# A change to a kernel

A Trainium2 kernel in Tile. Each change is traced through the code before it is run; then its result is given, and at the end why.

## The kernel

This version passes the check below. Lines that stand in the diff are not repeated here, as marked.

~~~python
from contextlib import ExitStack
# ... lines 2 to 14 stand in the diff
KD = D // P
E = 8
# ... lines 17 to 24 stand in the diff
    tc: tile.TileContext,
    x: bass.AP,
    adj: bass.AP,
    gnn_w: list,
    gnn_a: list,
    router: list,
    w1: list,
    b1: list,
    w2: list,
    b2: list,
    bg: bass.AP,
    gbias: bass.AP,
# ... lines 37 to 84 stand in the diff
                nc.tensor.transpose(
                    pt[:, k * P : (k + 1) * P], gw[l][:, k, o * P : (o + 1) * P], ident
                )
            nc.vector.tensor_copy(wt[:, o, :], pt)
        for k in range(KD):
            pa = ps_c.tile([P, 2], F32, tag="c", name=f"pa{l}_{k}")
            for o in range(KD):
                nc.tensor.matmul(
                    pa,
                    lhsT=wt[:, o, k * P : (k + 1) * P],
                    rhs=av[:, o, :],
# ... lines 96 to 206 stand in the diff
                    lhsT=xt[:, k, t * P : (t + 1) * P],
                    rhs=gw[l][:, k, :],
                    start=(k == 0),
                    stop=(k == KD - 1),
                )
            if t % 2 == 0:
# ... lines 213 to 253 stand in the diff
                nc.tensor.matmul(
                    po[:, j, :],
                    lhsT=pT[:, 2 * h + j, :],
                    rhs=wh[:, 2 * h + j, 0:D],
# ... lines 258 to 276 stand in the diff
                nc.tensor.matmul(
                    pl[:, t, :],
                    lhsT=tT[:, k, t * P : (t + 1) * P],
                    rhs=rw[l][:, k, :],
                    start=(k == 0),
                    stop=(k == KD - 1),
                )
# ... lines 284 to 409 stand in the diff
    from concourse.bass_utils import run_bass_kernel_spmd as _run
    a = {n: _np.ascontiguousarray(v) for n, v in inputs.items()}
    def laid(v):
        return _np.ascontiguousarray(v)
    def scores(v):
        return laid(v.reshape(2, KD, P).transpose(2, 1, 0))
    def hidden(v):
        return laid(v.reshape(E, -1, P).transpose(2, 0, 1))
    nc = _bacc.Bacc("TRN2", target_bir_lowering=False, num_devices=1)
    arrays = {}
    def given(name, v):
        arrays[f"in_{name}_dram"] = v
        return nc.dram_tensor(
            f"in_{name}_dram", v.shape, mybir.dt.from_np(v.dtype), kind="ExternalInput"
        ).ap()
    n, g, d = a["x"].shape
    args = [
        given("x", a["x"].reshape(n * g, d)),
        given("adj", a["adj"].reshape(n * g, g)),
        [given(f"gnn_w{l}", a[f"L{l}_gnn_W"]) for l in range(2)],
        [given(f"gnn_a{l}", scores(a[f"L{l}_gnn_a"])) for l in range(2)],
        [given("router0", laid(a["L0_ffn_router_w"].T)), given("router1", a["L1_ffn_Wg"])],
        [given("w1_0", a["L0_ffn_w1"]), given("w1_1", a["L1_ffn_W1"])],
        [given("b1_0", hidden(a["L0_ffn_b1"])), given("b1_1", hidden(a["L1_ffn_b1"]))],
        [given("w2_0", a["L0_ffn_w2"]), given("w2_1", a["L1_ffn_W2"])],
        [given("b2_0", a["L0_ffn_b2"]), given("b2_1", a["L1_ffn_b2"])],
        given("bg", a["L1_ffn_bg"]),
        given("bias", a["L1_ffn_bias"]),
    ]
    out = nc.dram_tensor("out_dram", (n * g, d), F32, kind="ExternalOutput").ap()
    with tile.TileContext(nc) as tc:
        adj_ffn_kernel(tc, *args, out)
    r = _run(nc, [arrays], core_ids=[0])
    return r.results[0]["out_dram"].reshape(n, g, d)
~~~

## The check

Each version is built for the chip and then run in the instruction-level simulator with its race detector on. The run must end, and the outputs must be finite and agree with the reference within bounds. A version can fail by a data race, a semaphore race, a deadlock, NaN or inf, wrong values, a read of memory that it has not written, or a refusal by the build. The simulator fills memory that was never written with NaN and refuses most reads of bytes that still belong to an earlier tile. Tile gives a tile its slot at its first write; tiles of one tag take their slots in the order in which the code first writes them, while other ready work may be reordered; a deadlock over slots is found when the kernel is built.

## Change 1, to the kernel above

~~~diff
--- before.py
+++ after.py
@@ -2,13 +2,14 @@
 import concourse.bass as bass
 import concourse.tile as tile
 from concourse import mybir
-from concourse.masks import make_identity
+from concourse.masks import make_identity, make_upper_triangular
 from concourse._compat import with_exitstack
 F32 = mybir.dt.float32
 I32 = mybir.dt.int32
 AF = mybir.ActivationFunctionType
 ALU = mybir.AluOpType
 AX = mybir.AxisListType
+SP = mybir.EngineType.SP
 P = 128
 NG = 64
 D = 256
@@ -17,8 +18,13 @@
 TT = 4
 TB = TT * P
 NEG_BIG = 9000000000000000.0
+POS_BIG = 1e38
 LN_EPS = 1e-5
 ALPHA = 0.2
+SL = 256
+ST = SL // P
+ROW = D + 4
+META = D
 @with_exitstack
 def adj_ffn_kernel(
     ctx: ExitStack,
@@ -37,48 +43,86 @@
     out: bass.AP,
 ):
     nc = tc.nc
-    NB = x.shape[0] // TB
+    N = x.shape[0]
+    NT = N // P
+    NB = N // TB
+    CAP = N + SL
+    NS = 2 * N // SL + E - 1
+    DUMP = 2 * N
     HC = [w.shape[2] // P for w in w1]
+    O2 = [KD * h * P for h in HC]
+    OB2 = [o + h * D for o, h in zip(O2, HC)]
+    OB1 = [o + D for o in OB2]
+    WC = [o + h for o, h in zip(OB1, HC)]
     const = ctx.enter_context(tc.tile_pool(name="const", bufs=1))
-    xpool = ctx.enter_context(tc.tile_pool(name="xpool", bufs=4))
-    mpool = ctx.enter_context(tc.tile_pool(name="mpool", bufs=3))
     work = ctx.enter_context(tc.tile_pool(name="work", bufs=2))
     small = ctx.enter_context(tc.tile_pool(name="small", bufs=2))
-    hpool = ctx.enter_context(tc.tile_pool(name="hpool", bufs=2))
-    ps_c = ctx.enter_context(tc.tile_pool(name="ps_c", bufs=3, space=bass.MemoryType.PSUM))
-    ps_h = ctx.enter_context(tc.tile_pool(name="ps_h", bufs=3, space=bass.MemoryType.PSUM))
-    ps_y = ctx.enter_context(tc.tile_pool(name="ps_y", bufs=2, space=bass.MemoryType.PSUM))
+    slot = ctx.enter_context(tc.tile_pool(name="slot", bufs=2))
+    ps_c = ctx.enter_context(tc.tile_pool(name="ps_c", bufs=4, space=bass.MemoryType.PSUM))
+    ps_s = ctx.enter_context(tc.tile_pool(name="ps_s", bufs=1, space=bass.MemoryType.PSUM))
     x_t = x.rearrange("(b t p) d -> b p t d", t=TT, p=P)
     adj_t = adj.rearrange("(b t p) j -> b p t j", t=TT, p=P)
     out_t = out.rearrange("(b t p) d -> b p t d", t=TT, p=P)
-    def load_block(b):
-        xb = xpool.tile([P, TT, D], F32, tag="xb", name=f"xb_{b}")
-        nc.sync.dma_start(out=xb, in_=x_t[b])
-        ai = work.tile([P, TT, NG], I32, tag="adj", name=f"adj_{b}")
-        nc.sync.dma_start(out=ai, in_=adj_t[b])
-        return xb, ai
-    first = load_block(0)
+    def dram(name, shape):
+        return nc.dram_tensor(name, shape, F32, kind="Internal").ap()
+    lists = [dram(f"lists{l}", (E * CAP + E * SL, ROW)) for l in range(2)]
+    res = [dram(f"res{l}", (2 * N + SL, D)) for l in range(2)]
+    xres = [dram(f"xres{l}", (N, D)) for l in range(2)]
+    wcat = [dram(f"wcat{l}", (E, P, WC[l])) for l in range(2)]
+    res_t = [r[0 : 2 * N, :].rearrange("(b t p k) d -> b p t (k d)", t=TT, p=P, k=2) for r in res]
+    xres_t = [r.rearrange("(b t p) d -> b p t d", t=TT, p=P) for r in xres]
     ident = const.tile([P, P], F32, name="ident")
     make_identity(nc, ident)
-    eps = const.tile([P, 1], F32, name="eps")
-    nc.gpsimd.memset(eps, LN_EPS)
+    imod = const.tile([P, NG], F32, name="imod")
+    nc.gpsimd.tensor_tensor(imod, ident[:, 0:NG], ident[:, NG : 2 * NG], ALU.add)
+    same = const.tile([P, P], F32, name="same")
+    nc.gpsimd.memset(same, 0.0)
+    for g in range(2):
+        r = slice(g * NG, (g + 1) * NG)
+        nc.gpsimd.memset(same[r, r], 1.0)
+    before = const.tile([P, P], F32, name="before")
+    make_upper_triangular(nc, before, 1.0, diag=False)
+    ones = const.tile([P, P], F32, name="ones")
+    nc.gpsimd.memset(ones, 1.0)
+    nhalf = const.tile([P, TT], F32, name="nhalf")
+    nc.gpsimd.memset(nhalf, -0.5)
     order = const.tile([P, E], F32, name="order")
+    eidx = const.tile([P, E], F32, name="eidx")
+    start = const.tile([P, E], F32, name="start")
+    upto = const.tile([P, E, E], F32, name="upto")
+    nc.gpsimd.memset(upto, 0.0)
     for e in range(E):
         nc.gpsimd.memset(order[:, e : e + 1], float(E - e))
-    p_bd = [const.tile([P, TT, P], F32, name=f"p_bd{i}") for i in range(2)]
-    for t in p_bd:
+        nc.gpsimd.memset(eidx[:, e : e + 1], float(e))
+        nc.gpsimd.memset(start[:, e : e + 1], float(e * CAP))
+        nc.gpsimd.memset(upto[:, e, 0 : e + 1], 1.0)
+    def counted(name, shape, pattern, base, mult):
+        ti = const.tile(shape, I32, name=f"{name}_i")
+        nc.gpsimd.iota(ti, pattern=pattern, base=base, channel_multiplier=mult)
+        t = const.tile(shape, F32, name=name)
+        nc.vector.tensor_copy(t, ti)
+        return t
+    token2 = counted("token2", [P, NT], [[2 * P, NT]], 0, 2)
+    steps = counted("steps", [P, N // SL], [[SL, N // SL]], 0, 0)
+    snum = counted("snum", [P, NS], [[1, NS]], 0, 0)
+    pad = const.tile([P, ST, ROW], F32, name="pad")
+    nc.gpsimd.memset(pad, 0.0)
+    padm = counted("padm", [P, ST], [[P, ST]], DUMP - 1, 1)
+    nc.vector.tensor_copy(pad[:, :, META : META + 1], padm.unsqueeze(2))
+    nc.gpsimd.memset(pad[:, :, META + 1 : META + 2], -1.0)
+    padrow = counted("padrow", [P, ST], [[P, ST]], 0, 1)
+    pT_bd = [const.tile([P, TT, P], F32, name=f"pT_bd{i}") for i in range(2)]
+    for t in pT_bd:
         nc.gpsimd.memset(t, 0.0)
     gw = []
-    ga2 = []
     for l in range(2):
-        gw.append(const.tile([P, KD, D + 1], F32, name=f"gw{l}"))
-        ga2.append(const.tile([P, KD, P], F32, name=f"ga2_{l}"))
+        gw.append(const.tile([P, KD, D + 2], F32, name=f"gw{l}"))
         av = const.tile([P, KD, 2], F32, name=f"av{l}")
         nc.sync.dma_start(
             out=gw[l][:, :, 0:D], in_=gnn_w[l].rearrange("(k p) f -> p k f", p=P)
         )
         nc.sync.dma_start(out=av, in_=gnn_a[l])
-        wt = work.tile([P, KD, D], F32, tag="wh", name=f"wt{l}", bufs=1)
+        wt = work.tile([P, KD, D], F32, tag="xt", name=f"wt{l}")
         for o in range(KD):
             pt = ps_c.tile([P, D], F32, tag="c", name=f"pwt{l}_{o}")
             for k in range(KD):
@@ -96,111 +140,85 @@
                     start=(o == 0),
                     stop=(o == KD - 1),
                 )
-            wa = const.tile([P, 2], F32, name=f"wa{l}_{k}")
-            nc.vector.tensor_copy(wa, pa)
-            nc.vector.tensor_copy(gw[l][:, k, D : D + 1], wa[:, 0:1])
-            nc.vector.tensor_copy(ga2[l][:, k, :], wa[:, 1:2].to_broadcast([P, P]))
-    rw, b1s, b2s, w1s, w2s = [], [], [], [], []
+            nc.vector.tensor_copy(gw[l][:, k, D : D + 2], pa)
+    rw = []
     for l in range(2):
         t = const.tile([P, KD, E], F32, name=f"rw{l}")
-        nc.gpsimd.dma_start(out=t, in_=router[l].rearrange("(k p) e -> p k e", p=P))
+        nc.sync.dma_start(out=t, in_=router[l].rearrange("(k p) e -> p k e", p=P))
         rw.append(t)
-        t = const.tile([E, D], F32, name=f"b2_{l}")
-        nc.gpsimd.dma_start(out=t, in_=b2[l])
-        b2s.append(t)
-        t = const.tile([P, E, HC[l]], F32, name=f"b1_{l}")
-        nc.gpsimd.dma_start(out=t, in_=b1[l])
-        b1s.append(t)
-        w1s.append([])
-        w2s.append([])
+    gb2 = const.tile([P, 2, E], F32, name="gb2")
+    nc.sync.dma_start(out=gb2[:, 0, :], in_=bg.partition_broadcast(P))
+    nc.sync.dma_start(out=gb2[:, 1, :], in_=gbias.partition_broadcast(P))
+    def gather_weights(l):
+        q = nc.scalar
         for e in range(E):
-            t = const.tile([P, KD, HC[l] * P], F32, name=f"w1_{l}_{e}")
-            nc.gpsimd.dma_start(out=t, in_=w1[l][e].rearrange("(k p) f -> p k f", p=P))
-            w1s[l].append(t)
-            t = const.tile([P, HC[l], D], F32, name=f"w2_{l}_{e}")
-            nc.gpsimd.dma_start(out=t, in_=w2[l][e].rearrange("(k p) f -> p k f", p=P))
-            w2s[l].append(t)
-    gate_bias = const.tile([P, 2, E], F32, name="gate_bias")
-    nc.gpsimd.dma_start(out=gate_bias[:, 0, :], in_=bg.partition_broadcast(P))
-    nc.gpsimd.dma_start(out=gate_bias[:, 1, :], in_=gbias.partition_broadcast(P))
-    def mask_of(b, ai):
-        m = mpool.tile([P, TT, NG], F32, tag="m", name=f"m_{b}")
-        nc.vector.tensor_scalar(m, ai, 0.0, None, ALU.is_gt)
-        neg = mpool.tile([P, TT, NG], F32, tag="neg", name=f"neg_{b}")
-        nc.vector.tensor_scalar(neg, m, 1.0, NEG_BIG, ALU.subtract, ALU.mult)
-        return m, neg
-    def layernorm(xb, tag, name):
+            q.dma_start(
+                out=wcat[l][e, :, 0 : O2[l]].rearrange("p (k f) -> p k f", k=KD),
+                in_=w1[l][e].rearrange("(k p) f -> p k f", p=P),
+            )
+            q.dma_start(
+                out=wcat[l][e, :, O2[l] : OB2[l]].rearrange("p (k f) -> p k f", k=HC[l]),
+                in_=w2[l][e].rearrange("(k p) f -> p k f", p=P),
+            )
+        tb = work.tile([P, E, D], F32, tag="b2", name=f"tb{l}", bufs=1)
+        q.dma_start(
+            out=tb,
+            in_=b2[l].rearrange("e d -> (e d)").partition_broadcast(P).rearrange(
+                "p (e d) -> p e d", e=E
+            ),
+        )
+        if l == 0:
+            nc.vector.tensor_scalar(tb, tb, -1.0, None, ALU.add)
+        q.dma_start(out=wcat[l][:, :, OB2[l] : OB1[l]].rearrange("e p d -> p e d"), in_=tb)
+        t1 = work.tile([P, E, HC[l]], F32, tag="b1", name=f"t1_{l}")
+        q.dma_start(out=t1, in_=b1[l])
+        with nc.allow_non_contiguous_dma(reason="a few words of bias"):
+            q.dma_start(out=wcat[l][:, :, OB1[l] : WC[l]].rearrange("e p f -> p e f"), in_=t1)
+    def mask_of(b):
+        ai = work.tile([P, TT, NG], I32, tag="adj", name=f"adj_{b}")
+        nc.sync.dma_start(out=ai, in_=adj_t[b])
+        m = work.tile([P, TT, NG], F32, tag="cap", name=f"cap_{b}")
+        nc.gpsimd.tensor_scalar(m, ai, 0.0, POS_BIG, ALU.is_gt, ALU.mult)
+        nc.gpsimd.tensor_scalar(m, m, NEG_BIG, None, ALU.subtract)
+        return m
+    def layernorm(xb, outs, name):
         st = small.tile([P, TT, 6], F32, tag="st", name=f"st_{name}")
         mv = small.tile([P, TT, 2], F32, tag="mv", name=f"mv_{name}")
         for t in range(TT):
             nc.vector.bn_stats(st[:, t, :], xb[:, t, :])
             nc.vector.bn_aggr(mv[:, t, :], st[:, t, :])
-        sd = small.tile([P, TT], F32, tag="sd", name=f"sd_{name}")
-        nc.scalar.activation(sd, mv[:, :, 1], AF.Sqrt, bias=eps)
+        ve = small.tile([P, TT], F32, tag="ve", name=f"ve_{name}")
+        nc.vector.tensor_scalar(ve, mv[:, :, 1], LN_EPS, None, ALU.add)
         rs = small.tile([P, TT], F32, tag="rs", name=f"rs_{name}")
-        nc.vector.reciprocal(rs, sd)
-        xn = work.tile([P, TT, D], F32, tag=tag, name=f"xn_{name}", bufs=1)
-        for t in range(TT):
-            nc.vector.tensor_scalar(
-                xn[:, t, :],
-                xb[:, t, :],
-                mv[:, t, 0:1],
-                rs[:, t : t + 1],
-                ALU.subtract,
-                ALU.mult,
-            )
-        return xn
-    def transposed(xn, tag, name, bufs=1):
-        xt = work.tile([P, KD, TB], F32, tag=tag, name=f"xt_{name}", bufs=bufs)
+        nc.gpsimd.tensor_tensor(rs, ve, nhalf, ALU.pow)
+        nb = small.tile([P, TT], F32, tag="nb", name=f"nb_{name}")
+        nc.vector.scalar_tensor_tensor(nb, mv[:, :, 0], -1.0, rs, ALU.mult, ALU.mult)
+        for t in range(TT):
+            nc.scalar.activation(
+                outs(t), xb[:, t, :], AF.Identity, bias=nb[:, t : t + 1], scale=rs[:, t : t + 1]
+            )
+    def transposed(src, tag, name):
+        xt = work.tile([P, KD, TB], F32, tag=tag, name=f"xt_{name}")
         for k in range(KD):
             pt = ps_c.tile([P, TB], F32, tag="c", name=f"pt_{name}_{k}")
             for t in range(TT):
                 nc.tensor.transpose(
-                    pt[:, t * P : (t + 1) * P], xn[:, t, k * P : (k + 1) * P], ident
+                    pt[:, t * P : (t + 1) * P], src[:, t, k * P : (k + 1) * P], ident
                 )
             if k % 2 == 0:
                 nc.vector.tensor_copy(xt[:, k, :], pt)
             else:
                 nc.scalar.copy(xt[:, k, :], pt)
         return xt
-    def largest(lg, name):
-        mx = small.tile([P, TT], F32, tag="mx", name=f"mx_{name}", bufs=4)
-        nc.vector.tensor_reduce(mx, lg, AX.X, ALU.max)
-        eq = small.tile([P, TT, E], F32, tag="eq", name=f"eq_{name}")
-        nc.vector.tensor_tensor(
-            eq, lg, mx.unsqueeze(2).to_broadcast([P, TT, E]), ALU.is_equal
-        )
-        nc.vector.tensor_tensor(
-            eq, eq, order.unsqueeze(1).to_broadcast([P, TT, E]), ALU.mult
-        )
-        mo = small.tile([P, TT], F32, tag="mo", name=f"mo_{name}")
-        nc.vector.tensor_reduce(mo, eq, AX.X, ALU.max)
-        oh = small.tile([P, TT, E], F32, tag="oh", name=f"oh_{name}", bufs=4)
-        nc.vector.tensor_tensor(
-            oh, eq, mo.unsqueeze(2).to_broadcast([P, TT, E]), ALU.is_equal
-        )
-        return mx, oh
-    def attend(l, b, xb, mask):
+    def attend(l, b, xb, xs):
         name = f"g{l}_{b}"
-        m, neg = mask
-        xn = layernorm(xb, "xn", name)
-        yield
+        m = mask_of(b)
+        xn = work.tile([P, TT, D], F32, tag="xn", name=f"xn_{name}")
+        layernorm(xs, lambda t: xn[:, t, :], name)
         xt = transposed(xn, "xt", name)
-        yield
-        ps2 = ps_c.tile([P, TT, P], F32, tag="c", name=f"ps2_{name}")
-        for k in range(KD):
-            nc.tensor.matmul(
-                ps2.rearrange("p t j -> p (t j)"),
-                lhsT=ga2[l][:, k, :],
-                rhs=xt[:, k, :],
-                start=(k == 0),
-                stop=(k == KD - 1),
-            )
-        s2 = work.tile([P, TT, P], F32, tag="s2", name=f"s2_{name}")
-        nc.scalar.copy(s2, ps2)
-        wh = work.tile([P, TT, D + 1], F32, tag="wh", name=f"wh_{name}", bufs=1)
-        for t in range(TT):
-            pw = ps_c.tile([P, D + 1], F32, tag="c", name=f"pw_{name}_{t}")
+        wh = work.tile([P, TT, D + 2], F32, tag="wh", name=f"wh_{name}")
+        for t in range(TT):
+            pw = ps_c.tile([P, D + 2], F32, tag="c", name=f"pw_{name}_{t}")
             for k in range(KD):
                 nc.tensor.matmul(
                     pw,
@@ -213,41 +231,46 @@
                 nc.vector.tensor_copy(wh[:, t, :], pw)
             else:
                 nc.scalar.copy(wh[:, t, :], pw)
-            if t % 2 == 1:
-                yield
+        sm2 = work.tile([P, TT, NG], F32, tag="sm2", name=f"sm2_{name}")
+        nc.gpsimd.tensor_tensor(
+            sm2,
+            imod.unsqueeze(1).to_broadcast([P, TT, NG]),
+            wh[:, :, D + 1 : D + 2].to_broadcast([P, TT, NG]),
+            ALU.mult,
+        )
+        pe = ps_c.tile([P, TT, NG], F32, tag="c", name=f"pe_{name}")
+        nc.tensor.matmul(pe, lhsT=same, rhs=sm2, start=True, stop=False)
+        nc.tensor.matmul(
+            pe,
+            lhsT=ident,
+            rhs=wh[:, :, D : D + 1].to_broadcast([P, TT, NG]),
+            start=False,
+            stop=True,
+        )
         ee = work.tile([P, TT, NG], F32, tag="ee", name=f"ee_{name}")
-        for g in range(2):
-            r = slice(g * NG, (g + 1) * NG)
-            nc.vector.tensor_tensor(
-                ee[r], s2[r, :, r], wh[r, :, D : D + 1].to_broadcast([NG, TT, NG]), ALU.add
-            )
         if l == 1:
+            nc.scalar.copy(ee, pe)
             nc.vector.scalar_tensor_tensor(ee, ee, ALPHA, ee, ALU.mult, ALU.max)
-        nc.vector.tensor_tensor(ee, ee, m, ALU.mult)
-        nc.vector.tensor_tensor(ee, ee, neg, ALU.add)
+            nc.vector.tensor_tensor(ee, ee, m, ALU.min)
+        else:
+            nc.vector.tensor_tensor(ee, pe, m, ALU.min)
         mx = small.tile([P, TT], F32, tag="emx", name=f"emx_{name}")
-        nc.vector.tensor_reduce(mx, ee, AX.X, ALU.max)
-        nc.vector.tensor_tensor(
-            ee, ee, mx.unsqueeze(2).to_broadcast([P, TT, NG]), ALU.subtract
-        )
-        nc.scalar.activation(ee, ee, AF.Exp)
+        nc.vector.tensor_reduce(mx, ee, AX.X, ALU.max, negate=True)
         sm = small.tile([P, TT], F32, tag="esm", name=f"esm_{name}")
-        nc.vector.tensor_reduce(sm, ee, AX.X, ALU.add)
-        nc.vector.reciprocal(sm, sm)
-        pb = p_bd[l]
-        for g in range(2):
-            r = slice(g * NG, (g + 1) * NG)
-            nc.vector.tensor_tensor(
-                pb[r, :, r], ee[r], sm[r].unsqueeze(2).to_broadcast([NG, TT, NG]), ALU.mult
-            )
-        yield
-        yield
-        pp = ps_c.tile([P, TT, P], F32, tag="c", name=f"pp_{name}")
-        for t in range(TT):
-            nc.tensor.transpose(pp[:, t, :], pb[:, t, :], ident)
-        pT = work.tile([P, TT, P], F32, tag="s2", name=f"pT_{name}")
-        nc.vector.tensor_copy(pT, pp)
-        yield
+        for t in range(TT):
+            nc.scalar.activation(
+                ee[:, t, :], ee[:, t, :], AF.Exp, bias=mx[:, t : t + 1],
+                accum_out=sm[:, t : t + 1],
+            )
+        rc = small.tile([P, TT], F32, tag="erc", name=f"erc_{name}")
+        nc.vector.reciprocal(rc, sm)
+        nc.vector.tensor_tensor(ee, ee, rc.unsqueeze(2).to_broadcast([P, TT, NG]), ALU.mult)
+        pp = ps_c.tile([NG, TT, P], F32, tag="c", name=f"pp_{name}")
+        for t in range(TT):
+            nc.tensor.transpose(pp[:, t, :], ee[:, t, :], ident)
+        pT = pT_bd[b % 2]
+        nc.vector.tensor_copy(pT[0:NG, :, 0:NG], pp[:, :, 0:NG])
+        nc.scalar.copy(pT[NG:P, :, NG:P], pp[:, :, NG:P])
         for h in range(TT // 2):
             po = ps_c.tile([P, 2, D], F32, tag="c", name=f"po_{name}_{h}")
             for j in range(2):
@@ -258,19 +281,41 @@
                     start=True,
                     stop=True,
                 )
-            xh = xb[:, 2 * h : 2 * h + 2, :]
+            r = slice(2 * h, 2 * h + 2)
             ex = work.tile([P, 2, D], F32, tag="ex", name=f"ex_{name}_{h}")
-            nc.vector.tensor_scalar(ex, po, 0.0, None, ALU.min)
-            nc.vector.scalar_tensor_tensor(xh, po, 0.0, xh, ALU.max, ALU.add)
-            nc.scalar.activation(ex, ex, AF.Exp)
-            nc.vector.scalar_tensor_tensor(xh, ex, -1.0, xh, ALU.add, ALU.add)
-        yield
-    def route(l, b, xb, got):
+            nc.scalar.activation(ex, po, AF.Exp)
+            nc.vector.scalar_tensor_tensor(xb[:, r, :], po, 0.0, xs[:, r, :], ALU.max, ALU.add)
+            nc.vector.scalar_tensor_tensor(
+                xb[:, r, :], ex, 1.0, xb[:, r, :], ALU.min, ALU.add
+            )
+    def largest(lg, name):
+        mx = small.tile([P, TT], F32, tag="mx", name=f"mx_{name}", bufs=4)
+        nc.vector.tensor_reduce(mx, lg, AX.X, ALU.max)
+        eq = small.tile([P, TT, E], F32, tag="eq", name=f"eq_{name}")
+        nc.vector.tensor_tensor(
+            eq, lg, mx.unsqueeze(2).to_broadcast([P, TT, E]), ALU.is_equal
+        )
+        nc.vector.tensor_tensor(
+            eq, eq, order.unsqueeze(1).to_broadcast([P, TT, E]), ALU.mult
+        )
+        mo = small.tile([P, TT], F32, tag="mo", name=f"mo_{name}", bufs=4)
+        nc.vector.tensor_reduce(mo, eq, AX.X, ALU.max)
+        oh = small.tile([P, TT, E], F32, tag="oh", name=f"oh_{name}", bufs=4)
+        nc.vector.tensor_tensor(
+            oh, eq, mo.unsqueeze(2).to_broadcast([P, TT, E]), ALU.is_equal
+        )
+        return mx, mo, oh
+    cs = [const.tile([P, NT, 2], F32, name=f"cs{l}") for l in range(2)]
+    base = [start, start]
+    scatters = {}
+    def unordered(group, ins, keep=()):
+        tc.declare_no_dep(ins.ins, group=group, reason="rows of different tokens")
+        tc.add_to_no_dep_group(group, ins.ins)
+    def route(l, b, xb):
         name = f"r{l}_{b}"
-        tn = layernorm(xb, "xn", name)
-        yield
-        tT = transposed(tn, f"tT{l}", name, bufs=2)
-        yield
+        tn = work.tile([P, TT, ROW], F32, tag="tn", name=f"tn_{name}")
+        layernorm(xb, lambda t: tn[:, t, 0:D], name)
+        tT = transposed(tn, "tT", name)
         pl = ps_c.tile([P, TT, E], F32, tag="c", name=f"pl_{name}")
         for t in range(TT):
             for k in range(KD):
@@ -284,126 +329,237 @@
         lg = small.tile([P, TT, E], F32, tag="lg", name=f"lg_{name}")
         if l == 0:
             nc.vector.tensor_copy(lg, pl)
+            nc.gpsimd.tensor_tensor(xb, xb, tn[:, :, 0:D], ALU.add)
         else:
-            nc.vector.tensor_tensor(
-                lg, pl, gate_bias[:, 0:1, :].to_broadcast([P, TT, E]), ALU.add
-            )
-            nc.vector.tensor_tensor(
-                lg, lg, gate_bias[:, 1:2, :].to_broadcast([P, TT, E]), ALU.add
-            )
-        m1, oh1 = largest(lg, f"{name}a")
+            nc.vector.tensor_tensor(lg, pl, gb2[:, 0:1, :].to_broadcast([P, TT, E]), ALU.add)
+            nc.vector.tensor_tensor(lg, lg, gb2[:, 1:2, :].to_broadcast([P, TT, E]), ALU.add)
+        nc.sync.dma_start(out=xres_t[l][b], in_=xb)
+        m1, o1, oh1 = largest(lg, f"{name}a")
         l2 = small.tile([P, TT, E], F32, tag="l2", name=f"l2_{name}")
         nc.vector.scalar_tensor_tensor(l2, oh1, -1e30, lg, ALU.mult, ALU.add)
-        m2, oh2 = largest(l2, f"{name}b")
+        m2, o2, oh2 = largest(l2, f"{name}b")
+        mm = small.tile([P, TT, E], F32, tag="mm", name=f"mm_{name}")
+        nc.vector.tensor_tensor(mm, oh1, oh2, ALU.add)
+        pn = ps_c.tile([P, 2, TT * E], F32, tag="c", name=f"pn_{name}")
+        mf = mm.rearrange("p t e -> p (t e)")
+        nc.tensor.matmul(pn[:, 0, :], lhsT=before, rhs=mf, start=True, stop=True)
+        nc.tensor.matmul(pn[:, 1, :], lhsT=ones, rhs=mf, start=True, stop=True)
+        at = small.tile([P, TT + 1, E], F32, tag="at", name=f"at_{name}")
+        nc.vector.tensor_copy(at[:, 0, :], base[l])
+        for t in range(TT):
+            nc.vector.tensor_tensor(
+                at[:, t + 1, :], at[:, t, :], pn[:, 1, t * E : (t + 1) * E], ALU.add
+            )
+        base[l] = at[:, TT, :]
+        ps = small.tile([P, TT, E], F32, tag="ps", name=f"ps_{name}")
+        nc.vector.tensor_tensor(
+            ps, pn[:, 0, :].rearrange("p (t e) -> p t e", e=E), at[:, 0:TT, :], ALU.add
+        )
+        pos = small.tile([P, 2, TT], F32, tag="pos", name=f"pos_{name}")
+        for k, oh in enumerate((oh1, oh2)):
+            nc.vector.tensor_tensor(oh, oh, ps, ALU.mult)
+            nc.vector.tensor_reduce(pos[:, k, :], oh, AX.X, ALU.add)
+        ix = small.tile([P, 2, TT], I32, tag="ix", name=f"ix_{name}")
+        nc.vector.tensor_copy(ix, pos)
+        r = slice(b * TT, (b + 1) * TT)
+        nc.vector.tensor_copy(tn[:, :, META : META + 1], token2[:, r].unsqueeze(2))
+        nc.vector.tensor_scalar(
+            tn[:, :, META + 1 : META + 2], o1.unsqueeze(2), -1.0, float(E), ALU.mult, ALU.add
+        )
+        for t in range(TT):
+            for k in range(2):
+                ins = nc.gpsimd.indirect_dma_start(
+                    out=lists[l],
+                    out_offset=bass.IndirectOffsetOnAxis(ap=ix[:, k, t : t + 1], axis=0),
+                    in_=tn[:, t, :],
+                    in_offset=None,
+                )
+                unordered(f"lists{l}", ins)
         q = small.tile([P, TT], F32, tag="q", name=f"q_{name}")
         nc.vector.tensor_tensor(q, m2, m1, ALU.subtract)
         nc.scalar.activation(q, q, AF.Exp)
         c1 = small.tile([P, TT], F32, tag="c1", name=f"c1_{name}")
         nc.vector.tensor_scalar(c1, q, 1.0, None, ALU.add)
         nc.vector.reciprocal(c1, c1)
-        nc.vector.tensor_tensor(q, q, c1, ALU.mult)
-        cb = small.tile([P, TT, E], F32, tag=f"cb{l}", name=f"cb_{name}")
-        nc.vector.tensor_tensor(
-            cb, oh1, c1.unsqueeze(2).to_broadcast([P, TT, E]), ALU.mult
-        )
-        nc.vector.tensor_tensor(
-            oh2, oh2, q.unsqueeze(2).to_broadcast([P, TT, E]), ALU.mult
-        )
-        nc.vector.tensor_tensor(cb, cb, oh2, ALU.add)
-        if l == 0:
-            nc.vector.tensor_tensor(xb, xb, tn, ALU.add)
-        yield
-        yield
-        pc = ps_c.tile([E, TT, P], F32, tag="c", name=f"pc_{name}")
-        for t in range(TT):
-            nc.tensor.transpose(pc[:, t, :], cb[:, t, :], ident)
-        cT = work.tile([E, TT, P], F32, tag="cT", name=f"cT_{name}")
-        nc.vector.tensor_copy(cT, pc)
-        yield
-        for h in range(TT // 2):
-            pb = ps_c.tile([P, 2, D], F32, tag="c", name=f"pb_{name}_{h}")
+        nc.vector.tensor_copy(cs[l][:, r, 0:1], c1.unsqueeze(2))
+        nc.vector.tensor_tensor(cs[l][:, r, 1:2], q.unsqueeze(2), c1.unsqueeze(2), ALU.mult)
+    def plan(l):
+        b = base[l]
+        for h in range(ST):
+            pr = small.tile([P, E], F32, tag="pr", name=f"pr{l}_{h}")
+            nc.vector.tensor_tensor(
+                pr, b, padrow[:, h : h + 1].to_broadcast([P, E]), ALU.add
+            )
+            pi = small.tile([P, E], I32, tag="pi", name=f"pi{l}_{h}")
+            nc.vector.tensor_copy(pi, pr)
+            for e in range(E):
+                ins = nc.gpsimd.indirect_dma_start(
+                    out=lists[l],
+                    out_offset=bass.IndirectOffsetOnAxis(ap=pi[:, e : e + 1], axis=0),
+                    in_=pad[:, h, :],
+                    in_offset=None,
+                )
+                unordered(f"lists{l}", ins)
+        n = small.tile([P, E], F32, tag="n", name=f"n{l}")
+        nc.vector.tensor_tensor(n, b, start, ALU.subtract)
+        K = N // SL
+        gt = work.tile([P, E, K], F32, tag="gt", name=f"gt{l}", bufs=1)
+        nc.vector.tensor_tensor(
+            gt,
+            n.unsqueeze(2).to_broadcast([P, E, K]),
+            steps.unsqueeze(1).to_broadcast([P, E, K]),
+            ALU.is_gt,
+        )
+        ns = small.tile([P, E], F32, tag="ns", name=f"ns{l}")
+        nc.vector.tensor_reduce(ns, gt, AX.X, ALU.add)
+        cu = small.tile([P, E, E], F32, tag="cu", name=f"cu{l}")
+        nc.vector.tensor_tensor(cu, upto, ns.unsqueeze(1).to_broadcast([P, E, E]), ALU.mult)
+        cum = small.tile([P, E], F32, tag="cum", name=f"cum{l}")
+        nc.vector.tensor_reduce(cum, cu, AX.X, ALU.add)
+        ge = work.tile([P, NS, E], F32, tag="ge", name=f"ge{l}", bufs=1)
+        nc.vector.tensor_tensor(
+            ge,
+            cum.unsqueeze(1).to_broadcast([P, NS, E]),
+            snum.unsqueeze(2).to_broadcast([P, NS, E]),
+            ALU.is_le,
+        )
+        es = const.tile([P, NS], F32, name=f"es{l}")
+        nc.vector.tensor_reduce(es, ge, AX.X, ALU.add)
+        nc.vector.tensor_tensor(ge, ge, ns.unsqueeze(1).to_broadcast([P, NS, E]), ALU.mult)
+        us = small.tile([P, NS], F32, tag="us", name=f"us{l}")
+        nc.vector.tensor_reduce(us, ge, AX.X, ALU.add)
+        nc.vector.tensor_tensor(us, snum, us, ALU.subtract)
+        un = small.tile([P, NS], F32, tag="un", name=f"un{l}")
+        nc.vector.scalar_tensor_tensor(un, es, float(CAP // SL), us, ALU.mult, ALU.add)
+        tab = const.tile([P, 2, NS], I32, name=f"tab{l}")
+        nc.vector.tensor_copy(tab[:, 0, :], un)
+        nc.vector.tensor_scalar(tab[:, 1, :], es, float(E - 1), None, ALU.min)
+        return es, tab
+    def run_slot(l, s, es, tab):
+        name = f"s{l}_{s}"
+        func = AF.Gelu if l == 0 else AF.Relu
+        u = nc.values_load(
+            tab[0:1, 0, s : s + 1], engines=[SP], min_val=0, max_val=(E * CAP + E * SL) // SL - 1,
+            skip_runtime_bounds_check_because="the plan's units are within the lists",
+        )
+        e = nc.values_load(
+            tab[0:1, 1, s : s + 1], engines=[SP], min_val=0, max_val=E - 1,
+            skip_runtime_bounds_check_because="the plan's experts are below E",
+        )
+        wc = slot.tile([P, WC[l]], F32, tag="wc", name=f"wc_{name}", bufs=3)
+        nc.sync.dma_start(
+            out=wc, in_=wcat[l][bass.ds(e, 1), :, :].rearrange("o p f -> (o p) f")
+        )
+        xg = slot.tile([P, ST, ROW], F32, tag="xg", name=f"xg_{name}", bufs=3)
+        nc.sync.dma_start(
+            out=xg, in_=lists[l][bass.ds(u * SL, SL), :].rearrange("(t p) d -> p t d", p=P)
+        )
+        to = slot.tile([P, ST], I32, tag="to", name=f"to_{name}", bufs=3)
+        nc.vector.scalar_tensor_tensor(
+            to,
+            xg[:, :, META + 1],
+            es[:, s : s + 1],
+            xg[:, :, META],
+            ALU.not_equal,
+            ALU.add,
+        )
+        px = ps_s.tile([P, KD, SL], F32, tag="px", name=f"px_{name}")
+        for k in range(KD):
+            for t in range(ST):
+                nc.tensor.transpose(
+                    px[:, k, t * P : (t + 1) * P], xg[:, t, k * P : (k + 1) * P], ident
+                )
+        xT = slot.tile([P, KD, SL], F32, tag="xT", name=f"xT_{name}")
+        nc.vector.tensor_copy(xT, px)
+        hT = slot.tile([P, HC[l], SL], F32, tag="hT", name=f"hT_{name}")
+        for f in range(0, HC[l], 2):
+            ph = ps_s.tile([P, 2, SL], F32, tag="ph", name=f"ph_{name}_{f}", bufs=2)
             for j in range(2):
-                nc.tensor.matmul(
-                    pb[:, j, :], lhsT=cT[:, 2 * h + j, :], rhs=b2s[l], start=True, stop=True
-                )
-            xh = xb[:, 2 * h : 2 * h + 2, :]
-            nc.vector.tensor_tensor(xh, pb, xh, ALU.add)
-        got.append((tT, cb))
-        yield
-    def experts(l, b, xb, got):
-        tT, cb = got
-        func = AF.Gelu if l == 0 else AF.Relu
-        def first_product(e, hT):
-            for f in range(HC[l]):
-                ph = ps_h.tile([P, TB], F32, tag="h", name=f"ph{l}_{b}_{e}_{f}")
                 for k in range(KD):
+                    o = k * HC[l] * P + (f + j) * P
                     nc.tensor.matmul(
-                        ph,
-                        lhsT=w1s[l][e][:, k, f * P : (f + 1) * P],
-                        rhs=tT[:, k, :],
+                        ph[:, j, :],
+                        lhsT=wc[:, o : o + P],
+                        rhs=xT[:, k, :],
                         start=(k == 0),
                         stop=(k == KD - 1),
                     )
-                nc.scalar.activation(hT[:, f, :], ph, func, bias=b1s[l][:, e, f : f + 1])
-                yield
-        def second_product(e, hT):
-            for t in range(TT):
-                py = ps_y.tile([P, D], F32, tag="y", name=f"py{l}_{b}_{e}_{t}")
-                for f in range(HC[l]):
-                    nc.tensor.matmul(
-                        py,
-                        lhsT=hT[:, f, t * P : (t + 1) * P],
-                        rhs=w2s[l][e][:, f, :],
-                        start=(f == 0),
-                        stop=(f == HC[l] - 1),
-                    )
+                nc.scalar.activation(
+                    hT[:, f + j, :], ph[:, j, :], func,
+                    bias=wc[:, OB1[l] + f + j : OB1[l] + f + j + 1],
+                )
+        py = ps_s.tile([P, ST, D], F32, tag="py", name=f"py_{name}")
+        for t in range(ST):
+            for f in range(HC[l]):
+                nc.tensor.matmul(
+                    py[:, t, :],
+                    lhsT=hT[:, f, t * P : (t + 1) * P],
+                    rhs=wc[:, O2[l] + f * D : O2[l] + (f + 1) * D],
+                    start=(f == 0),
+                    stop=(f == HC[l] - 1),
+                )
+        ys = slot.tile([P, ST, D], F32, tag="ys", name=f"ys_{name}", bufs=3)
+        nc.vector.tensor_tensor(
+            ys, py, wc[:, OB2[l] : OB1[l]].unsqueeze(1).to_broadcast([P, ST, D]), ALU.add
+        )
+        for t in range(ST):
+            ins = nc.gpsimd.indirect_dma_start(
+                out=res[l],
+                out_offset=bass.IndirectOffsetOnAxis(ap=to[:, t : t + 1], axis=0),
+                in_=ys[:, t, :],
+                in_offset=None,
+            )
+            unordered(f"res{l}", ins)
+    def combined(l, b):
+        xb = work.tile([P, TT, D], F32, tag="xs", name=f"xc{l}_{b}")
+        nc.sync.dma_start(out=xb, in_=xres_t[l][b])
+        yb = work.tile([P, TT, 2 * D], F32, tag="yb", name=f"yb{l}_{b}")
+        nc.sync.dma_start(out=yb, in_=res_t[l][b])
+        for t in range(TT):
+            for k in range(2):
                 nc.vector.scalar_tensor_tensor(
-                    xb[:, t, :], py, cb[:, t, e : e + 1], xb[:, t, :], ALU.mult, ALU.add
-                )
-                yield
-        before = None
-        for e in range(E):
-            hT = hpool.tile([P, HC[l], TB], F32, tag=f"hT{l}", name=f"hT{l}_{b}_{e}")
-            yield from first_product(e, hT)
-            if before is not None:
-                yield from second_product(*before)
-            before = (e, hT)
-        yield from second_product(*before)
-        if l == 1:
-            nc.sync.dma_start(out=out_t[b], in_=xb)
-    def both(body, chain):
-        body, chain = iter(body), iter(chain)
-        going = True
-        while going:
-            going = False
-            for it in (body, body, chain):
-                for _ in it:
-                    going = True
-                    break
-    blocks = {}
-    def start_block(b):
-        xb, ai = first if b == 0 else load_block(b)
-        blocks[b] = {"xb": xb, "ai": ai, 0: [], 1: []}
-    def chain(l, b):
-        if b >= NB or b < 0:
-            return
-        s = blocks[b]
-        if l == 0:
-            s["mask"] = mask_of(b, s["ai"])
-        yield from attend(l, b, s["xb"], s["mask"])
-        yield from route(l, b, s["xb"], s[l])
-    def body(l, b):
-        if b >= NB or b < 0:
-            return
-        s = blocks[b]
-        yield from experts(l, b, s["xb"], s[l][0])
-    start_block(0)
-    both(body(0, -1), chain(0, 0))
-    for i in range(NB + 1):
-        if i + 1 < NB:
-            start_block(i + 1)
-        both(body(0, i), chain(0, i + 1))
-        both(body(1, i - 1), chain(1, i))
+                    xb[:, t, :],
+                    yb[:, t, k * D : (k + 1) * D],
+                    cs[l][:, b * TT + t, k : k + 1],
+                    xb[:, t, :],
+                    ALU.mult,
+                    ALU.add,
+                )
+        return xb
+    for e in range(E):
+        u = e * ST
+        nc.sync.dma_start(
+            out=lists[0][E * CAP + e * SL : E * CAP + (e + 1) * SL, :].rearrange(
+                "(t p) d -> p t d", p=P
+            ),
+            in_=pad,
+        )
+        nc.sync.dma_start(
+            out=lists[1][E * CAP + e * SL : E * CAP + (e + 1) * SL, :].rearrange(
+                "(t p) d -> p t d", p=P
+            ),
+            in_=pad,
+        )
+    gather_weights(0)
+    gather_weights(1)
+    for l in range(2):
+        for b in range(NB):
+            xb = work.tile([P, TT, D], F32, tag="xb", name=f"xb{l}_{b}")
+            if l == 0:
+                xl = work.tile([P, TT, D], F32, tag="xs", name=f"xl_{b}")
+                nc.sync.dma_start(out=xl, in_=x_t[b])
+                xs = work.tile([P, TT, D], F32, tag="xs1", name=f"xs_{b}")
+                nc.gpsimd.tensor_scalar(xs, xl, 1.0, None, ALU.subtract)
+            else:
+                xs = combined(0, b)
+            attend(l, b, xb, xs)
+            route(l, b, xb)
+        es, tab = plan(l)
+        for s in range(NS):
+            run_slot(l, s, es, tab)
+    for b in range(NB):
+        xb = combined(1, b)
+        nc.sync.dma_start(out=out_t[b], in_=xb)
 def kernel(**inputs):
     import numpy as _np
     import concourse.bacc as _bacc
~~~

### Trace

1. Hunks in order.
 - Constants: SL=256, ST=2, ROW=260, META=256, POS_BIG.
 - Setup: DRAM buffers `lists`, `res`, `xres`, `wcat`; pools `slot`, `ps_c` (4), `ps_s`; masks, counters, `pad`, `pT_bd`.
 - Weights: `gw` widens to D+2; `gather_weights` packs experts into `wcat`.
 - Attention: mask by min, scores by two matmuls, exp with `accum_out`, block-diagonal `pT`.
 - Routing: prefix counts, scatter of token rows into `lists`.
 - `plan`, `run_slot`, `combined`, and a new main loop replace the dense expert loop.

2. PSUM space. `ps_c` holds four slots of tag "c", the largest [P, 512] fp32, one bank each: 4. `ps_s` holds `px` (2·256·4 = 2048 B, 1 bank), `ph` with bufs=2 (2 banks) and `py` (1 bank). The total is 8 of 8, so it fits. SBUF loses all resident expert weights and gains tiles of a few KiB; the sum cannot be formed without N and HC.

3. Scores. Is `pe` the same sum as before? `imod[k,j]` is 1 where k mod 64 = j. `same` sums inside a 64-row group, so the first matmul gives s2 of node j of row i's group. The second adds `wh[:, :, D : D + 1]` through `ident` with start=False. Both write the same 256 columns, first with start=True, so the second accumulates. Column D+1 of `gw` comes from `pa`, which has two columns.

4. Mask: `(ai>0)*1e38 - 9e15` gives about 1e38 or -9e15, and min keeps or replaces the score. A fully masked row has max -9e15, and exp(0)=1, so the sum is finite. `negate=True` supplies the negative bias for Exp. `accum_out` writes every `sm` column before the reciprocal.

5. `pT`: quadrants [0:64,0:64] and [64:128,64:128] are rewritten each block; the rest keeps the zeros from `nc.gpsimd.memset(t, 0.0)`. VectorE and ScalarE both read the `pp` bank. The Trainium skill's PSUM page says even two reads collide, so they must be ordered; Tile orders same-bank accesses of two engines within a tensor. The same holds for `po`, read by ScalarE and then VectorE.

6. ELU constant. `xs` is x-1, then max(po,0)+min(exp,1) is added, so the -1 is supplied. Layer 1 takes `xs = combined(0, b)`; the missing -1 comes from `tb` minus 1 in layer 0's b2. Weights c1 and q·c1 sum to 1, so exactly -1 arrives. LayerNorm does not see the shift. Layer 1's b2 is not shifted, as `combined(1, b)` needs.

7. Positions. `before` with diag=False counts earlier partitions as lhsT; `ones` gives tile totals. `at[:,0]` starts at `start` = e·CAP. For trip b=0 the base is `start`; b=1 reads `at[:, TT, :]` of b=0; tag "at" has two slots, so b=2 reuses b=0's slot after b=1 has read it. `plan(0)` reads the last one before layer 1 allocates more. `mm` is built before the in-place `oh*ps`, and `l2` is formed earlier still.

8. List capacity. A token picks two distinct experts, so one expert has at most N rows; 256 pad rows follow: N+256 = CAP, staying below the next expert. A slot's last row is below n+256, so each row read from an expert's list is a token or a pad row.

9. Slots. NS = 2N/256 + 7. Used slots number at least 2N/256, so at most 7 are spare. For a spare, es=8, un = 8·CAP/256 + (s − total), index 0 to 6 in the eight-slot pad area written by the static DMAs. The weight index is clipped by min(es, 7). First slot: cum of expert 0 above 0 gives es=0, us=0. All in bounds.

10. Output row. META holds 2·token; META+1 holds E−o1, the first expert's index. `not_equal` to es adds 0 or 1. Pads carry DUMP−1+t·128+p and −1, giving DUMP+0..255, the last rows of `res` (2N+256). `res_t` takes only 0:2N, and every one of those is written once. Each c column matches: k=0 uses c1, k=1 uses q·c1.

11. Are columns 258 and 259 of `tn` written? Writes cover 0:D, META and META+1; `in_=tn[:, t, :]` moves 260 columns. So the scatter copies two never-written words per row to DRAM, and `xg` reloads them. In `run_slot`, transposes read columns 0:256, and the index uses 256 and 257 only. No arithmetic reads 258 or 259, so a NaN there stays in copies. A check applied to plain DMA sources would stop here (G); the printed lines do not settle that.

12. Are the scatters unordered? `unordered(f"res{l}", ins)` removes edges inside the group. Token rows differ, but pad rows of different slots share DUMP rows: spare slots each write all 256. The Trainium skill's DMA page says DMAs on one queue are not ordered in their writes, so these writes can overlap in time. No line reads these rows, so values are safe; whether the detector, given the declared group, reports it is open (B). In `lists`, group members write distinct rows and do not collide.

13. Readers. The `xg` load and `res_t` load are ordinary accesses outside the groups, so Tile's tracking must order them after the scatters. `wcat` writes precede dynamic reads in code order. No lone increments or waits are hand-written.

14. Slots for deadlock. Tag "xs" serves `xl` and `xc`, each consumed within its block; "oh" and "mo" have four slots for two uses per block; `b2` with bufs=1 waits only for layer 0's own store. `ys`, `to`, `xg` and `wc` have three and are consumed in the slot. No later tile beyond the slots of its tag is needed to free an earlier one.

15. Operands. `scalar_tensor_tensor` into I32 holds small exact integers. GpSimd operands are all SBUF. Every VectorE op has at most one PSUM tensor. HC must be even for the `f+j` pair; the inputs are not printed.

16. Weighing. Arithmetic, bounds and slot plan close. Two hazards remain: unwritten pad columns moved by the scatter, met first if it is reported, and unordered dump-row writes. Neither reaches an output. The riskiest new access is the row scatter from `tn`, whose unwritten words are kept out of arithmetic by the `k * P : (k + 1) * P` transposes. The forecast is a narrow pass.

Verdict before the run: it passes the check (chance of passing: 54 in 100).

### Result

The version read memory that it had not written, or went out of bounds.

~~~text
RuntimeError: Attempt to read data for sbuf tensor tn_r0_0_369 (id: 64) accessed memory that's partially uninitialized
~~~

## Trying a fix

Step 11 found this fault. `tn_r0_0` in the message is `tn` of layer 0, block 0: the scatter's `in_=tn[:, t, :]` reads all ROW = 260 columns, and columns 258 and 259 have no write. A repair can write both before the scatter.

~~~diff
--- before.py
+++ after.py
@@ -363,4 +363,5 @@
         nc.vector.tensor_copy(ix, pos)
         r = slice(b * TT, (b + 1) * TT)
+        nc.vector.memset(tn[:, :, META + 2 : ROW], 0.0)
         nc.vector.tensor_copy(tn[:, :, META : META + 1], token2[:, r].unsqueeze(2))
         nc.vector.tensor_scalar(
~~~

With the memset, columns 0:256, 256, 257 and 258:260 are all written in both layers before the scatters, which Tile orders after it. `pad` is already filled whole, so every listed row is complete. No tile, slot or byte is added. The risk is a second fault hidden by the early stop: the overlapping writes to the dump rows of `res`, or ordering of the grouped scatters against their readers. A pass is more likely than not. Chance of passing: 72 in 100.

The patched version failed with a data race.

~~~text
RaceCondition: Single-core race (core 0)
WRITE(res0) without proper synchronization with prior op WRITE(res0) that updates DMASW7_49 to 560, but this WRITE only waited on DMASW7_49 >= 544. Both are SDMA packets (numbered per (queue, engine) ring, over the whole run, in the order their producers registered them): prior is packet #279 on SWDGE queue 0 (qPoolDynamic) engine 0; current is packet #280 on SWDGE queue 0 (qPoolDynamic) engine 0: same ring (engine 0), but no packet from #279 up to (not including) #280 carries DMB or WB, and a bit on the later packet itself orders nothing before it. Remedy: DMB or WB on the earlier packet (or  [cut]
[cut]
~~~

### A second try, on top of the first

The first fault is gone, and one that it hid shows, the hazard of step 12. Packets #279 and #280, one ring, both write `res0`; the later waited for DMASW7_49 >= 544, the earlier ends at 560. The message is cut and names no rows. Token rows 2·token and 2·token+1 are unique, but every pad row gets DUMP-1+t·128+p plus 1, whatever its slot. The last slots of two experts, or two spare slots, thus write the same DUMP rows, while `unordered(f"res{l}", ins)` claims different rows. Two writes in one ring are not ordered. The repair must make that claim true: slot s moves its pad rows, known by -1 in META+1, by s·SL, and `res` holds NS·SL such rows. Dropping the group would instead undo the unordered scatter.

~~~diff
--- before.py
+++ after.py
@@ -67,5 +67,5 @@
         return nc.dram_tensor(name, shape, F32, kind="Internal").ap()
     lists = [dram(f"lists{l}", (E * CAP + E * SL, ROW)) for l in range(2)]
-    res = [dram(f"res{l}", (2 * N + SL, D)) for l in range(2)]
+    res = [dram(f"res{l}", (2 * N + NS * SL, D)) for l in range(2)]
     xres = [dram(f"xres{l}", (N, D)) for l in range(2)]
     wcat = [dram(f"wcat{l}", (E, P, WC[l])) for l in range(2)]
@@ -456,4 +456,9 @@
             out=xg, in_=lists[l][bass.ds(u * SL, SL), :].rearrange("(t p) d -> p t d", p=P)
         )
+        td = slot.tile([P, ST], F32, tag="td", name=f"td_{name}", bufs=3)
+        nc.vector.tensor_scalar(
+            td, xg[:, :, META + 1], -1.0, float(s * SL), ALU.is_le, ALU.mult
+        )
+        nc.vector.tensor_tensor(td, td, xg[:, :, META], ALU.add)
         to = slot.tile([P, ST], I32, tag="to", name=f"to_{name}", bufs=3)
         nc.vector.scalar_tensor_tensor(
@@ -461,5 +466,5 @@
             xg[:, :, META + 1],
             es[:, s : s + 1],
-            xg[:, :, META],
+            td,
             ALU.not_equal,
             ALU.add,
~~~

Pad rows of slot s now go to DUMP + s·SL + 0..255, below 2N + NS·SL; token rows add zero and keep their place. No two scatters of a layer share a row of `res`, and the `lists` scatters, already disjoint, were not the ones reported. `td` adds three slots of two words, little SBUF. The remaining risks are a tight SBUF total and a later hazard at the readers of `res` or in layer 1. A pass is likely. Chance of passing: 77 in 100.

The patched version passed the check.

The first run confirms the uninitialized read gone; the second confirms that, with the `res` hunks, the check passes (the patched version was not run on a chip). The hunks cure the race, since the rows now differ as the group claims, and the scatters stay unordered. They give up a larger `res`, a small tile, a memset per routed block and two VectorE instructions per slot. Setting `ROW` to the 258 words in use would mend the first fault too.

## Why change 1 failed

The rule that decides the first fault is the stated check: it fails a read of memory that the version has not written, and the run shows that a DMA's source counts as such a read. Before the change the normalised rows were not widened or moved by a DMA: `xn` was [P, TT, D] and `layernorm` wrote all of it.

A chip would not be harmed by this fault: the code copies the two words into `lists` and back into `xg`, but `run_slot` uses only words 0:256, `META` and `META + 1`.

The second fault falls under the check's rule on data races. Under this check writes to one row need an order even where no line reads the row, and the declared group takes away the order that Tile would have kept between the scatters. By the printed code no output depends on the dump rows, so this race alone would not change a result. Before the change each product was added into `xb` in SBUF, with no shared DRAM rows and no declared group.

The trace in hindsight. Step 11 found the exact words and the exact read, then left the case open: "A check applied to plain DMA sources would stop here (G); the printed lines do not settle that." The check text already lists "a read of memory that it has not written" with no exemption for copies. Comparing `D + 4` with the last written index, `META + 1`, was enough.

Step 12 found the second fault as well, and left open whether the detector would report it. The check lists a data race with no exemption for rows that nobody reads, and the reason given to the group, "rows of different tokens", is untrue of pad rows. The first run of a patch reported that race, and the patched version gives each slot its own pad rows.

Step 16 named both hazards and still forecast a pass because "Neither reaches an output", which answers neither a check on reads nor one on races.

To carry over. When a row is widened and moved whole by a DMA, list the columns written before it and compare them with the row length; under this check an unwritten word in the source fails even if no later line uses it. When writes are declared unordered, list every row they can name, dump rows included: a shared row is a race under this check even if nobody reads it, unless something else orders the writes.
